# A change to a kernel

A Trainium2 kernel in raw Bass. Each change is traced through the code before it is run; then its result is given, and at the end why.

## The inputs

The reference program's inputs, by name, type and shape:

~~~text
x: float32 [32, 128, 256]
ctx_1024: float32 [32, 128, 256]
L0_xattn_igate_w: float32 [8, 768]
L0_xattn_igate_b: float32 [8]
L0_xattn_fgate_w: float32 [8, 768]
L0_xattn_fgate_b: float32 [8]
L0_xattn_out_w: float32 [256]
L0_ffn_gate_w: float32 [256, 8]
L0_ffn_w1: float32 [8, 256, 1024]
L0_ffn_b1: float32 [8, 1024]
L0_ffn_w2: float32 [8, 1024, 256]
L0_ffn_b2: float32 [8, 256]
~~~

## The kernel

This version passes the check below. Parts that the changes do not touch are left out, as marked.

~~~python
from contextlib import ExitStack
import concourse.bass as bass
from concourse import mybir
ALU = mybir.AluOpType
ACT = mybir.ActivationFunctionType
AX = mybir.AxisListType.X
F32 = mybir.dt.float32
F16 = mybir.dt.float16
BF16 = mybir.dt.bfloat16
I32 = mybir.dt.int32
P = 128
R = 2 * P
# ... lines 13 to 16 left out
class Chain:
# ... lines 18 to 21 left out
    def inc(self, ins):
        self.n += 1
        ins.then_inc(self.sem, 1)
# ... lines 25 to 31 left out
def build(nc, x, ctx_in, igate_w, igate_b, fgate_w, fgate_b, out_w, gate_w, w1, b1, w2, b2, out):
    NB, S, D = x.shape
    NH = igate_b.shape[0]
    DH = D // NH
    HG = P // DH
    KC = D // P
    NE, _, F = w1.shape
    FC = F // P
    SB = 4
# ... lines 41 to 67 left out
    with ExitStack() as ctx:
        def sb(name, shape, dt=F32):
            return ctx.enter_context(nc.sbuf_tensor(name, shape, dt))
        def sem(name):
            return ctx.enter_context(nc.semaphore(name))
# ... lines 73 to 76 left out
        xres = xbuf[:, 1, :, :]
# ... lines 78 to 84 left out
        work = sb("work", [P, SB, D])
# ... lines 86 to 91 left out
        ident_h = sb("ident_bf16", [P, P], BF16)
        never = sb("minus_big_above", [P, P], BF16)
# ... lines 94 to 99 left out
        outw = sb("out_w_rows", [P, D])
# ... lines 101 to 120 left out
        xT = sb("xf_halves_turned", [P, 2, SB, KC, P], F16)
# ... lines 122 to 131 left out
        gs = sb("gates", [P, SB, 2, NH])
        nabs = sb("minus_abs_f", [P, SB, NH])
        ex1 = sb("exp_f", [P, SB, NH])
        lsg = sb("log_sigmoid", [P, SB, NH])
# ... lines 136 to 149 left out
        mask = sb("chosen", [P, SB, NE], BF16)
# ... lines 151 to 155 left out
        fill = sb("expert_fill", [P, NE])
# ... lines 157 to 163 left out
        ps_s = ctx.enter_context(nc.psum_tensor("scores", [P, HG, 512], F32))
        ps_h = ctx.enter_context(nc.psum_tensor("pv", [P, 512], F32))
        ps_m = ctx.enter_context(nc.psum_tensor("gate_bank", [P, 512], F32))
        ps_x = ctx.enter_context(nc.psum_tensor("route_bank", [P, 512], F32))
        ps_t = ctx.enter_context(nc.psum_tensor("turn_bank", [P, 512], F32))
        ps_gate = ps_m[:, 0:G * 2].rearrange("p (j a h) -> p j a h", j=SB, a=2)
# ... lines 170 to 178 stand in the diff
        s_tl = sem("tiles_listed")
        s_ij = sem("tile_numbers")
        c_tl = Chain(sem("tile_list_steps"), 0)
        s_c0 = sem("zeroed")
# ... lines 183 to 189 left out
        s_xr = sem("x_residual_in")
        s_ctx = sem("ctx_in")
        s_w = [sem(f"weights_in{p}") for p in range(2)]
        s_hi = sem("weights_high")
        s_lo = sem("weights_low")
# ... lines 195 to 208 left out
        s_ho = sem("h_scaled")
        s_hw = sem("h_weighted")
# ... lines 211 to 213 left out
        s_te = sem("qk_high")
        s_ql = sem("qk_halves")
# ... lines 216 to 227 left out
        s_mld = sem("max_log_d_ready")
        s_en = sem("exp_minus_max_ready")
        s_ee = sem("decay_ready")
        s_s = sem("scores_ready")
        s_cm = sem("c_ready")
# ... lines 233 to 238 left out
        s_x1 = sem("x1_ready")
# ... lines 240 to 244 left out
        s_xl = sem("xf_halves")
# ... lines 246 to 250 left out
        s_rec = sem("records_ready")
        s_sc = sem("table_scattered")
        s_rf = sem("records_free")
        def number(step):
            return step[0] * 2 + step[1]
# ... lines 256 to 266 left out
        with nc.Block() as block:
            @block.sync
            def _(sp):
                sp.dma_start(xin[:, :, :], xs_dram[0]).then_inc(s_x, 16)
                sp.dma_start(ctxb[:, :, :], ctx_dram[0]).then_inc(s_ctx, 16)
                sp.dma_start(xres[:, :, :], xs_dram[0]).then_inc(s_xr, 16)
                sp.dma_start(gwr, gate_w.rearrange("(k p) e -> p k e", p=P)).then_inc(s_const, 16)
                sp.dma_start(outw[:, :], out_w.partition_broadcast(P)).then_inc(s_const, 16)
# ... lines 275 to 277 left out
                sp.sem_inc(s_held, 1)
# ... lines 279 to 287 left out
                def load_x(step):
                    g = number(step)
                    sp.wait_ge(s_qn, g * SB)
                    sp.sem_inc(s_held, 1)
                    sp.dma_start(xin[:, :, :], xs_dram[g]).then_inc(s_x, 16)
                def load_ctx(step):
                    g = number(step)
                    sp.wait_ge(s_tq, g * SB)
                    sp.sem_inc(s_held, 1)
                    sp.wait_ge(s_vc, g)
                    sp.sem_inc(s_held, 1)
                    sp.dma_start(ctxb[:, :, :], ctx_dram[g]).then_inc(s_ctx, 16)
                def write_xf(step):
                    g = number(step)
                    sp.wait_ge(s_xf, (g + 1) * SB)
                    sp.sem_inc(s_held, 1)
                    sp.dma_start(xf_step[g], xfn[:, :, :]).then_inc(s_xfo, 16)
                def write_x1(step):
                    g = number(step)
                    sp.wait_ge(s_x1, g + 1)
                    sp.sem_inc(s_held, 1)
                    sp.dma_start(out_dram[g], xres[:, :, :]).then_inc(s_xo, 16)
                def prologue(step, nxt):
                    weights(0, 0)
                    weights(0, 1)
                    load_x(nxt)
                    load_ctx(nxt)
                def body(last, step, nxt, after_next):
# ... lines 316 to 334 stand in the diff
                    if nxt is not None:
                        sp.wait_ge(s_lo, g * SB + 3)
                        sp.sem_inc(s_held, 1)
                        weights(g * 2 + 2, 0)
                    write_x1(step)
                run_steps(sp, prologue, body, write_xf)
# ... lines 341 to 345 left out
            def _(pool):
                pool.sem_inc(s_rf, 1)
                pool.sem_inc(s_xfo, 16)
# ... lines 349 to 354 left out
                for zero in (ident_h, never, pick, unpick):
# ... lines 356 to 365 left out
                pool.affine_select(out=never[:, :], in_=never[:, :], compare_op=ALU.is_ge, fill=-BIG,
                                   base=0, pattern=[[1, P]], channel_multiplier=-1).then_inc(s_cp, 1)
                pool.affine_select(out=ident_h[:, :], in_=ident_h[:, :], compare_op=ALU.not_equal, fill=1.0,
# ... lines 369 to 375 left out
                                           channel_multiplier=1).then_inc(s_pick[n], 1)
                for p in range(2):
                    pool.memset(vaug[:, p, :, :, DH:DH + 1], 1.0).then_inc(s_cp, 1)
                pool.iota(it_rev[:, :, :], [[0, SB], [-1, NE]], base=NE, channel_multiplier=0).then_inc(s_cp, 1)
# ... lines 380 to 395 stand in the diff
                    pool.sem_inc(s_held, 1)
                    for j in range(SB):
                        for k in range(2):
                            pool.indirect_dma_start(
                                table, bass.IndirectOffsetOnAxis(ap=sloti[:, j, k:k + 1], axis=0),
                                rec[:, j, k, :], None, bounds_check=TABLE - 1,
                                oob_is_err=False).then_inc(s_sc, 16)
# ... lines 403 to 410 stand in the diff
                    pool.wait_ge(s_pv, NSTEP * SB)
                    pool.iota(it_j, [[1, NT]], base=0, channel_multiplier=0).then_inc(s_ij, 1)
                    scatter(step)
                run_steps(pool, lambda step, nxt: None, body, epilogue)
            @block.scalar
            def _(act):
                act.preload_act_table_set("natural_log_exp_and_others")
                for o, gate in ((0, igate_w), (NH, fgate_w)):
                    for r in range(HG):
                        act.dma_start(wraw[o + KC * r:o + KC * r + KC, :], gate[r::HG, :]).then_inc(s_const, 16)
# ... lines 421 to 450 left out
                def log_sigmoid(step):
                    g = number(step)
                    act.wait_ge(s_na, g + 1)
                    c_ax.begin(g)
                    c_ax.link(act, act.activation(ex1[:, :, :], nabs[:, :, :], ACT.Exp))
                    act.activation(lsg[:, :, :], ex1[:, :, :], ACT.Ln, bias=1.0).then_inc(s_ln, 1)
                    c_ax.end()
                def exp_minus_max(step):
                    g = number(step)
                    act.wait_ge(s_mld, g + 1)
                    for j in range(SB):
                        ins = act.activation(
                            en[:, step[1], j, :].rearrange("p (u k) -> p k u", u=KC),
                            mld[:, j * NH:(j + 1) * NH].rearrange("p (k u) -> p k u", u=KC), ACT.Exp, scale=-1.0)
                    ins.then_inc(s_en, 1)
                def decay(step, j):
                    g = number(step)
                    for r in range(2):
                        act.wait_ge(s_ar, (g * SB + j) * 2 + r + 1)
                        act.activation(E[:, j, HG * r:HG * r + HG, :].rearrange("p c s -> p (c s)"), ps_t[:, :],
                                       ACT.Exp).then_inc(s_ee, 1)
                def weights_high(step, n):
                    g, half, q = number(step), n % 2, n // 2
                    act.wait_ge(s_w[half], (g * 2 + (q + 1)) * 16)
                    if half == 0:
                        dst = w1s[:, bass.ds(g, 1), 0, q, :].rearrange("p a f -> p (a f)")
                    else:
                        dst = w2s[:, bass.ds(g, 1), 0, q * (FC // 2):(q + 1) * (FC // 2), :].rearrange(
                            "p a c d -> p (a c d)")
                    act.activation(dst, stage[:, half, :], ACT.Copy, scale=W_SCALE).then_inc(s_hi, 1)
                def h_out(step, j, first=False):
                    g = number(step)
                    act.wait_ge(s_pv, g * SB + j + 1)
                    if j == 0 and not first:
                        act.wait_ge(s_x1, g)
                    h = ps_h[:, 0:NH * (DH + 1)].rearrange("p (h e) -> p h e", h=NH)
                    act.activation(Hs[:, j, :, :], h, ACT.Copy)
                    act.activation(work[:, j, :].rearrange("p (h e) -> p h e", h=NH), h[:, :, 0:DH],
                                   ACT.Square).then_inc(s_hev, 1)
                def h_guess(step):
                    c_ah.begin(number(step))
                    rsqrt_guess(hv[:, :], hln[:, :], hy[:, :], c_ah, s_hve, s_hy, number(step) + 1)
                    c_ah.end()
                def x1_guess(step):
                    c_al.begin(number(step))
                    rsqrt_guess(ve[:, :], lnv[:, :], rs[:, :], c_al, s_ve2, s_rs2, number(step) + 1)
                    c_al.end()
# ... lines 498 to 504 stand in the diff
                    act.activation(p2[:, :], m2[:, :], ACT.Exp, scale=1.0 / W_SCALE).then_inc(s_p2, 1)
                def prologue(step, nxt):
                    next_guess(step)
# ... lines 508 to 511 left out
                    log_sigmoid(step)
# ... lines 513 to 516 left out
                    for j in range(SB):
                        turned(nxt, j)
                    decay(step, 0)
# ... lines 520 to 561 stand in the diff
                    x1_normed(step)
                    xf_turned(step, 0)
                    xf_turned(step, 1)
                    second_gate(step)
                run_steps(act, prologue, body, epilogue)
            @block.tensor
            def _(pe):
# ... lines 569 to 571 left out
                def turn(step, j, first):
                    g = number(step)
                    pe.wait_ge(s_qn, g * SB + j + 1)
                    if not first:
                        pe.wait_ge(s_cm, (g - 1) * SB + 1)
                    for c in range(KC):
                        pe.transpose(ps_s[:, j, c * P:(c + 1) * P], normed[:, j, c * P:(c + 1) * P], ident[:, :])
                    for c in range(KC):
# ... lines 580 to 589 stand in the diff
                        first = j * NH + r * HG
                        pe.matmul(ps_t[:, :], parts[:, step[1], 0, :],
                                  pick[:, first:first + HG].unsqueeze(2).broadcast_to([3 * G, HG, P]),
                                  start=True, stop=False)
                        for u in range(HG):
                            pe.matmul(ps_t[:, u * P:(u + 1) * P],
                                      unpick[:, first + u:first + u + 1].broadcast_to([3 * G, P]),
# ... lines 597 to 606 stand in the diff
                        for c in range(2 * KC):
                            for n, (a, b) in enumerate(HALVES):
                                ins = pe.matmul(ps_m[:, j * 2 * NH:(j + 1) * 2 * NH], qkT[:, step[1], j, a, c, :],
                                                wg[:, b, c, :], start=(c == 0 and n == 0),
                                                stop=(c == 2 * KC - 1 and n == 2))
                    ins.then_inc(s_gt, 1)
# ... lines 613 to 621 left out
                def turn_max(step):
                    g = number(step)
                    pe.wait_ge(s_run, g + 1)
                    pe.sem_inc(s_held, 1)
                    pe.transpose(ps_ab, runs[0:G, 1, :], ident[0:G, 0:G]).then_inc(s_ab, 1)
                def scores(step, j):
                    g = number(step)
                    pe.wait_ge(s_cm, g * SB + j + 1)
                    for u in range(KC):
                        for n, (a, b) in enumerate(HALVES):
                            for k in range(HG):
                                r = slice(DH * k, DH * k + DH)
                                ins = pe.matmul(ps_s[:, k, u * P:(u + 1) * P], qkT[r, step[1], j, a, KC + u, :],
                                                qkT[r, step[1], j, b, u, :], start=(n == 0), stop=(n == 2))
                    ins.then_inc(s_s, 1)
                def times_v(step, j):
# ... lines 638 to 640 left out
                    for u in range(KC):
                        for k in range(HG):
                            h = u * HG + k
# ... lines 644 to 660 stand in the diff
                            for n, (a, b) in enumerate(HALVES):
                                ins = pe.matmul(ps_log[:, j, :], xT[:, a, j, c, :], gw[:, b, c, :],
                                                start=(c == 0 and n == 0), stop=(c == KC - 1 and n == 2))
                    ins.then_inc(s_lg, 1)
                def ranks(step):
# ... lines 666 to 668 left out
                    pe.matmul(ps_rank, tri_s[:, :], chosen, start=True, stop=False)
                    for d in range(1, SB):
                        pe.matmul(ps_rank[:, d * NE:], ones[:, :], chosen[:, 0:(SB - d) * NE], start=False,
                                  stop=(d == SB - 1))
                    for j in range(SB):
                        ins = pe.matmul(ps_tot, ones[:, :], mask[:, j, :], start=(j == 0), stop=(j == SB - 1))
                    ins.then_inc(s_rk, 1)
                def turn_weights():
                    pe.wait_ge(s_const, 16 * (2 * HG + 5))
                    for c in range(3 * KC):
                        ins = pe.transpose(ps_x[:, 16 * c:16 * c + 16], wraw[:, c * P:(c + 1) * P],
                                           ident[0:2 * NH, 0:2 * NH])
                    ins = pe.transpose(ps_x[:, 256:256 + NE * FC], b1raw, ident[0:NE * FC, 0:NE * FC])
                    ins.then_inc(s_wt, 1)
                def prologue(step, nxt):
# ... lines 684 to 686 left out
                    gates(step, True)
                    log_f_sum(step)
                    turn_a(step)
                    turn_max(step)
                    for j in range(SB):
                        turn(nxt, j, True)
# ... lines 693 to 734 stand in the diff
                run_steps(pe, prologue, body, epilogue)
            @block.vector
            def _(dve):
                for s, n in ((s_cm, 1), (s_hev, 2), (s_xl, 1)):
                    dve.sem_inc(s, n)
                dve.wait_ge(s_cp, 12)
                def refine(c, var, y, t):
                    c.link(dve, dve.tensor_tensor(t, y, y, ALU.mult))
                    c.link(dve, dve.scalar_tensor_tensor(out=t, in0=t, scalar=-0.5, in1=var, op0=ALU.mult, op1=ALU.mult))
                    c.link(dve, dve.scalar_tensor_tensor(out=y, in0=t, scalar=1.5, in1=y, op0=ALU.add, op1=ALU.mult))
                def stats(c, src, parts, mean_var, var_eps, ready):
# ... lines 746 to 748 left out
                    dve.sem_inc(s_held, 1)
# ... lines 750 to 752 left out
                    dve.tensor_scalar(var_eps[:, :], mean_var[:, :, 1], LN_EPS, None, ALU.add).then_inc(ready, 1)
# ... lines 754 to 757 left out
                def next_norm(step):
# ... lines 759 to 761 left out
                    dve.scalar_tensor_tensor(out=nb[:, :], in0=mv[:, :, 0], scalar=-1.0, in1=rs[:, :],
                                             op0=ALU.mult, op1=ALU.mult).then_inc(s_nb, 1)
                    c_dn.end()
                def centre_v(step):
                    ctx_h = ctxb[:, :, :].rearrange("p j (h e) -> p (j h) e", h=NH)
                    vs = vsum[:, :, :].rearrange("p j h -> p (j h)")
                    dve.wait_ge(s_ctx, (number(step) + 1) * 16)
                    dve.tensor_reduce(vs, ctx_h, AX, ALU.add).then_inc(s_vs, 1)
                    dve.wait_ge(s_vs, number(step) + 1)
                    v = vaug[:, step[1], :, :, :].rearrange("p j h e -> p (j h) e")[:, :, 0:DH]
                    dve.scalar_tensor_tensor(out=v, in0=vs.unsqueeze(2).broadcast_to([P, G, DH]), scalar=-1.0 / DH,
                                             in1=ctx_h, op0=ALU.mult, op1=ALU.add).then_inc(s_vc, 1)
                def q_low(step, j):
                    dve.wait_ge(s_te, number(step) * SB + j + 1)
                    hi, lo = (qkT[:, step[1], j, a, :, :].rearrange("p c t -> p (c t)") for a in range(2))
                    dve.tensor_tensor(lo, ps_s[:, j, :], hi, ALU.subtract).then_inc(s_ql, 1)
# ... lines 778 to 789 left out
                def log_f(step):
# ... lines 791 to 793 left out
                    dve.scalar_tensor_tensor(out=lsg[:, :, :], in0=f, scalar=0.0, in1=lsg[:, :, :], op0=ALU.min,
                                             op1=ALU.subtract).then_inc(s_ls, 1)
                def next_a(step):
# ... lines 797 to 799 left out
                    for r in range(3):
                        ins = dve.tensor_tensor(acol[:, r, :].rearrange("p (j h) -> p j h", j=SB), gs[:, :, 0, :],
                                                ps_cs.rearrange("p (j h) -> p j h", j=SB), ALU.subtract)
                    ins.then_inc(s_a, 1)
# ... lines 804 to 813 left out
                def split(step):
# ... lines 815 to 825 left out
                    dve.tensor_tensor(to[2 * G:, :, :], left[2 * G:, :, :], mid[2 * G:, :, :],
                                      ALU.subtract).then_inc(s_sp, 1)
                    c.end()
                def max_log_decay(step):
# ... lines 830 to 832 left out
                    dve.tensor_tensor(mld[:, :], csb[:, :], ps_ab, ALU.add).then_inc(s_mld, 1)
                    c_dg.end()
                def weights_low(step, n):
                    g, half, q = number(step), n % 2, n // 2
                    dve.wait_ge(s_hi, g * 4 + n + 1)
                    e, k = g, q
                    if half == 0:
                        hi, lo = (w1s[:, bass.ds(e, 1), a, k, :].rearrange("p a f -> p (a f)") for a in range(2))
                    else:
                        hi, lo = (w2s[:, bass.ds(e, 1), a, k * (FC // 2):(k + 1) * (FC // 2), :].rearrange("p a c d -> p (a c d)")
                                  for a in range(2))
                    dve.scalar_tensor_tensor(out=lo, in0=stage[:, half, :], scalar=W_SCALE, in1=hi, op0=ALU.mult,
                                             op1=ALU.subtract).then_inc(s_lo, 1)
                def c_of(step, j):
                    g = number(step)
                    dve.wait_ge(s_s, g * SB + j + 1)
                    dve.wait_ge(s_ee, (g * SB + j) * 2 + 2)
                    c = E[:, j, :, :].rearrange("p (k u) s -> p k (u s)", u=KC)
                    dve.scalar_tensor_tensor(out=c, in0=ps_s[:, :, 0:KC * P], scalar=QK_SCALE, in1=c,
                                             op0=ALU.mult, op1=ALU.mult).then_inc(s_cm, 1)
                def h_norm(step):
# ... lines 854 to 857 left out
                    sq = work[:, :, :].rearrange("p j (h e) -> p (j h) e", h=NH)
                    c.inc(dve.tensor_reduce(ssq[:, :], sq, AX, ALU.add))
                    rows = Hs[:, :, :, DH]
                    c.link(dve, dve.scalar_tensor_tensor(out=nrm[:, :, :], in0=rows, scalar=-1.0, in1=rows,
                                                         op0=ALU.mult, op1=ALU.max))
                    c.link(dve, dve.tensor_tensor(nrm[:, :, :], nrm[:, :, :], en[:, step[1], :, :], ALU.max))
                    n = nrm[:, :, :].rearrange("p j h -> p (j h)")
                    c.link(dve, dve.tensor_scalar(n, n, EPS, None, ALU.add))
                    c.link(dve, dve.reciprocal(rn[:, :], n))
                    c.link(dve, dve.tensor_tensor(hv[:, :], ssq[:, :], rn[:, :], ALU.mult))
# ... lines 868 to 874 stand in the diff
                    refine(c, hv[:, :], hy[:, :], ht[:, :])
# ... lines 876 to 889 stand in the diff
                    dve.wait_ge(s_x1, g + 1)
                    stats(c, xres[:, :, :], st, mv, ve, s_ve2)
                def x1_norm(step):
                    g, c = number(step), c_dl
                    dve.wait_ge(s_rs2, g + 1)
                    dve.scalar_tensor_tensor(out=nb[:, :], in0=mv[:, :, 0], scalar=-1.0, in1=rs[:, :],
                                             op0=ALU.mult, op1=ALU.mult).then_inc(s_xb, 1)
                def wide(ap):
                    return ap.unsqueeze(2).broadcast_to([P, SB, NE])
# ... lines 899 to 905 stand in the diff
                    c.link(dve, dve.tensor_reduce(m1[:, :], ps_log, AX, ALU.max))
                    c.link(dve, dve.tensor_tensor(dl[:, :, :], ps_log, wide(m1[:, :]), ALU.subtract))
                    c.link(dve, dve.scalar_tensor_tensor(out=key[:, :, :], in0=dl[:, :, :], scalar=0.0,
                                                         in1=revidx[:, :, :], op0=ALU.is_equal, op1=ALU.mult))
                    c.link(dve, dve.tensor_reduce(kmax[:, :], key[:, :, :], AX, ALU.max))
                    c.link(dve, dve.tensor_tensor(oh1[:, :, :], key[:, :, :], wide(kmax[:, :]), ALU.is_equal))
                    c.link(dve, dve.scalar_tensor_tensor(out=dl2[:, :, :], in0=oh1[:, :, :], scalar=-BIG,
                                                         in1=dl[:, :, :], op0=ALU.mult, op1=ALU.add))
# ... lines 914 to 916 left out
                    c.link(dve, dve.tensor_tensor(key[:, :, :], key[:, :, :], revidx[:, :, :], ALU.mult))
                    c.link(dve, dve.tensor_reduce(kmax[:, :], key[:, :, :], AX, ALU.max))
                    c.link(dve, dve.tensor_tensor(oh2[:, :, :], key[:, :, :], wide(kmax[:, :]), ALU.is_equal))
                    dve.tensor_tensor(mask[:, :, :], oh1[:, :, :], oh2[:, :, :], ALU.add).then_inc(s_mk, 1)
                def records(step):
                    g, c = number(step), c_dl
                    dve.wait_ge(s_rf, g + 1)
                    recf = rec[:, :, :, :].bitcast(F32)
                    dve.wait_ge(s_p2, g + 1)
                    c.link(dve, dve.tensor_scalar(den[:, :], p2[:, :], 1.0, None, ALU.add))
                    c.link(dve, dve.reciprocal(den[:, :], den[:, :]))
                    c.inc(dve.tensor_copy(recf[:, :, 0, 1], den[:, :]))
                    c.inc(dve.tensor_tensor(recf[:, :, 1, 1], den[:, :], p2[:, :], ALU.mult))
                    for k in range(2):
                        c.inc(dve.tensor_copy(rec[:, :, k, 0], tok[:, :]))
                    c.wait(dve)
                    dve.wait_ge(s_rk, g + 1)
                    c.inc(dve.tensor_scalar(tok[:, :], tok[:, :], float(SB * S), None, ALU.add))
                    c.link(dve, dve.tensor_tensor(rsum[:, :, :], ps_rank.rearrange("p (j e) -> p j e", j=SB),
                                                  fill[:, :].unsqueeze(1).broadcast_to([P, SB, NE]), ALU.add))
                    c.inc(dve.tensor_tensor(fill[:, :], fill[:, :], ps_tot, ALU.add))
                    for oh, t in ((oh1, tmp1), (oh2, tmp2)):
                        c.inc(dve.tensor_tensor(t[:, :, :], oh[:, :, :], rsum[:, :, :], ALU.mult))
                    c.wait(dve)
                    for k, t in enumerate((tmp1, tmp2)):
                        c.inc(dve.tensor_reduce(slotf[:, :, k], t[:, :, :], AX, ALU.add))
                    c.wait(dve)
                    dve.tensor_copy(sloti[:, :, :], slotf[:, :, :]).then_inc(s_rec, 1)
                    c.end()
                def constants():
# ... lines 947 to 961 left out
                    c_cd.link(dve, dve.scalar_tensor_tensor(out=wg[:, 1, :, :], in0=wgr[:, 0:2 * KC, :], scalar=W_SCALE,
                                                            in1=wg[:, 0, :, :], op0=ALU.mult, op1=ALU.subtract))
                    c_cd.link(dve, dve.tensor_scalar(gw[:, 0, :, :], gwr, W_SCALE, None, ALU.mult))
                    c_cd.link(dve, dve.scalar_tensor_tensor(out=gw[:, 1, :, :], in0=gwr, scalar=W_SCALE,
                                                            in1=gw[:, 0, :, :], op0=ALU.mult, op1=ALU.subtract))
                    dve.sem_inc(s_cd, 1)
                def prologue(step, nxt):
                    next_stats(step)
                    next_norm(step)
                    centre_v(step)
                    for j in range(SB):
                        q_low(step, j)
# ... lines 974 to 979 left out
                    running_max(step, True)
                    split(step)
                    max_log_decay(step)
# ... lines 983 to 1033 stand in the diff
                    x1_norm(step)
                    xf_low(step, 0)
                    xf_low(step, 1)
                    choose(step)
                    records(step)
                run_steps(dve, prologue, body, epilogue)
                one, c = slice(0, 1), c_tl
                big, small = slice(0, NE), slice(NE, NV)
# ... lines 1042 to 1044 left out
                c.link(dve, dve.tensor_tensor(cntf[:, big], fill[one, :], ebase[one, :], ALU.subtract))
                c.link(dve, dve.tensor_scalar(cnti[:, big], cntf[:, big], float(P - 1), None, ALU.add))
# ... lines 1047 to 1073 left out
                dve.tensor_tensor(rowi[:, :], rowf[:, :], jf[:, :], ALU.add).then_inc(s_tl, 1)
                c.link(dve, dve.tensor_tensor(exf[:, :], exf[:, :], pastf[:, :], ALU.add))
                dve.tensor_scalar(exi[:, :], exf[:, :], float(NE - 1), None, ALU.min).then_inc(s_tl, 1)
# ... lines 1077 to 1086 left out
        FQ = FC // 4
# ... lines 1088 to 1120 left out
        with nc.Block() as block:
            @block.sync
            def _(sp):
# ... lines 1124 to 1143 left out
            def _(pool):
                pool.sem_inc(s_af, FREE0)
                def gather(tr, ahead):
                    k = tr.slot(ahead)
                    pool.wait_ge(s_ig[k], tr.landed(ahead))
                    pool.sem_inc(s_held, 1)
# ... lines 1150 to 1153 left out
                def add_rows(tr):
                    k = tr.slot(-1)
                    for b in range(R // P):
                        pool.wait_ge(s_y, tr.t * 2 + (Y0 - 1 + b))
                        pool.sem_inc(s_held, 1)
                        pool.indirect_dma_start(out_rows, bass.IndirectOffsetOnAxis(ap=ids_s[:, k, b, 0:1], axis=0),
                                                yo[k][:, b, :], None, bounds_check=T - 1, oob_is_err=False,
                                                compute_op=ALU.add).then_inc(s_add, 16)
                    pool.wait_ge(s_add, tr.t * (16 * 2))
                    pool.sem_inc(s_af, 1)
# ... lines 1164 to 1175 left out
            def _(pe):
                def turn_rows(tr, ahead):
                    pe.wait_ge(s_gx[tr.slot(ahead)], tr.landed(ahead, 2))
                    for c in range(KC):
                        for b in range(tr.rows(ahead) // P):
                            ins = pe.transpose(ps_xt[:, c * R + b * P:c * R + b * P + P],
                                               xg[:, tr.slot(ahead), b, c * P:(c + 1) * P], ident[:, :])
                    ins.then_inc(s_xT, 1)
                def layer1(tr, expert, first):
                    for f in range(FC):
# ... lines 1186 to 1189 left out
                        for a, parts in ((0, (0, 1)), (1, (0,))):
                            for k in range(KC):
                                w = w1s[:, bass.ds(expert, 1), a, k, f * P:(f + 1) * P].rearrange("p a f -> p (a f)")
                                for b in parts:
                                    ins = pe.matmul(o, w, xh[:, tr.slot(0) % 2, b, k, 0:tr.rows(0)], start=(n == 0),
                                                    stop=(n == 3 * KC - 1))
                                    n += 1
                        if f % FQ == FQ - 1:
                            ins.then_inc(s_l1, 1)
                def layer2(tr, expert):
                    k = tr.slot(-1)
                    for f in range(FC):
                        if f % FQ == 0:
                            pe.wait_ge(s_hh, tr.t * 4 + (f // FQ - 3))
                        for n, (a, b) in enumerate(HALVES):
                            w = w2s[:, bass.ds(expert, 1), b, f, :].rearrange("p a d -> p (a d)")
                            for c in range(tr.rows(-1) // P):
                                ins = pe.matmul(ps_y[k % 2][:, c * D:(c + 1) * D],
# ... lines 1208 to 1210 left out
                    ins.then_inc(s_l2, 1)
                pe.sem_inc(s_l2, L20)
# ... lines 1213 to 1229 left out
            def _(act):
                act.preload_act_table_set("gelu_and_others")
                act.wait_ge(s_tl, 2)
                def turn(tr, first, left):
# ... lines 1234 to 1236 left out
                    for q in range(4):
# ... lines 1238 to 1240 left out
                        for n in range(FQ):
                            f = q * FQ + n
                            ins = act.activation(hf[:, f * R:f * R + tr.rows(0)],
                                                 ps_s[:, q, n * R:n * R + tr.rows(0)],
                                                 ACT.Gelu, bias=b1T[:, bass.ds(expert, 1), f], scale=1.0 / W_SCALE)
                        ins.then_inc(s_ge, 1)
                run_turns(act, turn)
            @block.vector
            def _(dve):
                dve.sem_inc(s_y, Y0)
                dve.wait_ge(s_tl, 2)
                dve.wait_ge(s_b2, 16)
                def split_rows(tr, ahead):
# ... lines 1254 to 1256 left out
                    hi, lo = (xh[:, tr.slot(ahead) % 2, w, :, 0:n] for w in range(2))
                    dve.tensor_copy(hi, src).then_inc(s_xhi, 1)
                    dve.wait_ge(s_xhi, tr.t + (ahead + 1))
                    dve.tensor_tensor(lo, src, hi, ALU.subtract).then_inc(s_xh, 1)
                def split_gelu(tr, q):
# ... lines 1262 to 1264 left out
                    hi, lo = (hh[tr.slot(0) % 2][:, a, q * FQ:(q + 1) * FQ, 0:tr.rows(0)] for a in range(2))
                    dve.tensor_copy(hi, src).then_inc(s_hhi, 1)
                    dve.wait_ge(s_hhi, tr.t * 4 + (q + 1))
                    dve.tensor_tensor(lo, src, hi, ALU.subtract).then_inc(s_hh, 1)
                def gate_rows(tr, expert):
# ... lines 1270 to 1272 left out
                    for b in range(tr.rows(-1) // P):
                        dve.scalar_tensor_tensor(
                            out=yo[k][:, b, :], in0=ps_y[k % 2][:, b * D:(b + 1) * D], scalar=1.0 / W_SCALE,
                            in1=b2r[:, bass.ds(expert, 1), :].rearrange("p a d -> p (a d)"), op0=ALU.mult,
                            op1=ALU.add).then_inc(s_yb, 1)
                    for b in range(tr.rows(-1) // P):
                        dve.wait_ge(s_yb, tr.t * 2 + (b - 1))
                        dve.tensor_scalar(yo[k][:, b, :], yo[k][:, b, :], ids_s[:, k, b, 1:2].bitcast(F32), None,
                                          ALU.mult).then_inc(s_y, 1)
                    if tr.rows(-1) < R:
                        dve.sem_inc(s_yb, 1)
                        dve.wait_ge(s_y, tr.t * 2 + (Y0 - 1))
                        dve.sem_inc(s_y, 1)
# ... lines 1286 to 1319 left out
~~~

## The check

Each version is built for the chip and then run in the instruction-level simulator with its race detector on. The run must end, and the outputs must be finite and agree with the reference within bounds. A version can fail by a data race, a semaphore race, a deadlock, NaN or inf, wrong values, a read of memory that it has not written, or a refusal by the build. The simulator fills memory that was never written with NaN and refuses most reads of bytes that still belong to an earlier tile. The race detector takes semaphore waits and drains, with what follows from them, as order. Queue order serves between TensorE's matmuls and transposes, except in the row-tile case below; on another engine it does not order a compute instruction's write after an earlier compute instruction's read, whatever the distance. It also counts as data races, when nothing orders them, two engines on one PSUM bank and 32-partition quadrant, reads included; two matmuls from different row tiles of one tiling mode into one bank and quadrant; and two Pool instructions in which different Q7 cores both read or both write the same 16 partitions, the cores being counted from each operand's start partition. A wait on an engine's compute instruction covers its earlier compute instructions. Most reads of SBUF or PSUM bytes last written under another tensor's name are refused, padding included.

## Change 1, to the kernel above

~~~diff
--- before.py
+++ after.py
@@ -170,9 +170,9 @@
         ps_cs = ps_m[:, 64:64 + G]
         ps_aT = ps_m[0:3 * G, 128:128 + P]
         ps_ab = ps_m[:, 256:256 + G]
-        ps_log = ps_x[:, 0:SB * NE].rearrange("p (j e) -> p j e", j=SB)
-        ps_rank = ps_x[:, 64:64 + SB * NE]
-        ps_tot = ps_x[:, 128:128 + NE]
+        ps_log = ps_m[:, 320:320 + SB * NE].rearrange("p (j e) -> p j e", j=SB)
+        ps_rank = ps_m[:, 384:384 + SB * NE]
+        ps_tot = ps_m[:, 448:448 + NE]
         s_held = sem("held")
         s_const = sem("const_in")
         s_b2 = sem("b2_in")
@@ -316,19 +316,18 @@
                     g = number(step)
                     if after_next is not None:
                         load_x(after_next)
-                    if last is not None:
-                        write_xf(last)
+                        load_ctx(after_next)
+                    if last is not None:
                         sp.wait_ge(s_lo, g * SB)
                         sp.sem_inc(s_held, 1)
                         weights(g * 2, 1)
+                        write_xf(last)
                         sp.wait_ge(s_xo, g * 16)
                         sp.sem_inc(s_held, 1)
                         sp.dma_start(xres[:, :, :], xs_dram[g]).then_inc(s_xr, 16)
                     sp.wait_ge(s_lo, g * SB + 1)
                     sp.sem_inc(s_held, 1)
                     weights(g * 2 + 1, 0)
-                    if after_next is not None:
-                        load_ctx(after_next)
                     sp.wait_ge(s_lo, g * SB + 2)
                     sp.sem_inc(s_held, 1)
                     weights(g * 2 + 1, 1)
@@ -380,16 +379,6 @@
                 pool.iota(it_base[:, :], [[T, NE]], base=0, channel_multiplier=0).then_inc(s_cp, 1)
                 pool.iota(it_tok[:, :], [[S, SB]], base=0, channel_multiplier=1).then_inc(s_cp, 1)
                 pool.wait_ge(s_tab, 16)
-                def x1_of(step):
-                    g = number(step)
-                    pool.wait_ge(s_ho, g + 1)
-                    pool.sem_inc(s_held, 1)
-                    pool.tensor_tensor(work[:, :, :], work[:, :, :],
-                                       outw[:, :].unsqueeze(1).broadcast_to([P, SB, D]), ALU.mult).then_inc(s_hw, 1)
-                    pool.wait_ge(s_hw, g + 1)
-                    pool.wait_ge(s_xr, (g + 1) * 16)
-                    pool.sem_inc(s_held, 1)
-                    pool.tensor_tensor(xres[:, :, :], xres[:, :, :], work[:, :, :], ALU.add).then_inc(s_x1, 1)
                 def scatter(step):
                     g = number(step)
                     pool.wait_ge(s_rec, g + 1)
@@ -403,8 +392,6 @@
                     pool.wait_ge(s_sc, (g + 1) * (2 * SB * 16))
                     pool.sem_inc(s_rf, 1)
                 def body(last, step, nxt, after_next):
-                    if nxt is not None:
-                        x1_of(step)
                     if last is not None:
                         scatter(last)
                 def epilogue(step):
@@ -498,7 +485,7 @@
                 def xf_turned(step, r):
                     g = number(step)
                     act.wait_ge(s_xt, g * (SB // 2) + r + 1)
-                    act.activation(xT[:, 0, 2 * r:2 * r + 2, :, :].rearrange("p j c t -> p (j c t)"), ps_x[:, :],
+                    act.activation(xT[:, 0, 2 * r:2 * r + 2, :, :].rearrange("p j c t -> p (j c t)"), ps_t[:, :],
                                    ACT.Copy).then_inc(s_xe, 1)
                 def second_gate(step):
                     act.wait_ge(s_m2, number(step) + 1)
@@ -520,42 +507,42 @@
                     decay(step, 1)
                 def body(last, step, nxt, after_next):
                     decay(step, 2)
+                    if nxt is not None:
+                        log_sigmoid(nxt)
                     decay(step, 3)
-                    if nxt is not None:
-                        log_sigmoid(nxt)
                     h_out(step, 0, last is None)
                     if last is not None:
-                        weights_high(last, 3)
                         x1_guess(last)
                     h_out(step, 1)
                     if last is not None:
+                        weights_high(last, 3)
                         x1_normed(last)
-                    weights_high(step, 0)
                     h_out(step, 2)
                     if last is not None:
                         xf_turned(last, 0)
+                    h_out(step, 3)
                     if after_next is not None:
                         next_guess(after_next)
                         c_an.end()
-                    h_out(step, 3)
+                    weights_high(step, 0)
                     if last is not None:
                         xf_turned(last, 1)
-                    weights_high(step, 1)
                     if nxt is not None:
                         exp_minus_max(nxt)
                     if after_next is not None:
                         next_normed(after_next, False)
+                    h_guess(step)
                     if nxt is not None:
                         decay(nxt, 0)
-                    h_guess(step)
-                    weights_high(step, 2)
-                    if last is not None:
-                        second_gate(last)
+                    weights_high(step, 1)
                     if after_next is not None:
                         for j in range(SB):
                             turned(after_next, j)
+                    if last is not None:
+                        second_gate(last)
                     if nxt is not None:
                         decay(nxt, 1)
+                    weights_high(step, 2)
                 def epilogue(step):
                     weights_high(step, 3)
                     x1_guess(step)
@@ -580,10 +567,12 @@
                         ins = pe.transpose(ps_s[:, j, (KC + c) * P:(KC + c + 1) * P],
                                            ctxb[:, j, c * P:(c + 1) * P], ident[:, :])
                     ins.then_inc(s_tq, 1)
-                def decay_args(step, j):
+                def decay_args(step, j, routed=None):
                     g = number(step)
                     if j == 0:
                         pe.wait_ge(s_sp, g * 2 + 2)
+                    if routed is not None:
+                        pe.wait_ge(s_xl, number(routed) * (SB // 2) + SB // 2 + 1)
                     for r in range(2):
                         if not (isinstance(g, int) and g * SB + j + r == 0):
                             pe.wait_ge(s_ee, (g * SB + j) * 2 + r)
@@ -597,10 +586,12 @@
                                       parts[:, step[1], 1, :], start=False, stop=False)
                         pe.matmul(ps_t[:, :], ident_h[:, :], never[:, :].unsqueeze(1).broadcast_to([P, HG, P]),
                                   start=False, stop=True).then_inc(s_ar, 1)
-                def gates(step, first):
+                def gates(step, first, routed=None):
                     g = number(step)
                     if not first:
                         pe.wait_ge(s_mld, g)
+                    if routed is not None:
+                        pe.wait_ge(s_rec, number(routed))
                     pe.wait_ge(s_cd, 1)
                     pe.wait_ge(s_ql, g * SB + SB)
                     for j in range(SB):
@@ -644,17 +635,25 @@
                             ins = pe.matmul(ps_h[:, h * (DH + 1):(h + 1) * (DH + 1)], E[:, j, k * KC + u, :],
                                             vaug[:, step[1], j, h, :], start=True, stop=True)
                     ins.then_inc(s_pv, 1)
-                def turn_xf(step, r):
-                    g = number(step)
+                def keep_busy(n):
+                    for _ in range(n):
+                        pe.matmul(ps_x[:, :], ident_h[:, :], never[:, :].unsqueeze(1).broadcast_to([P, HG, P]),
+                                  start=True, stop=True)
+                def turn_xf(step, r, after):
+                    g = number(step)
+                    if r == 0:
+                        pe.wait_ge(s_ee, (number(after) * SB + SB) * 2)
                     pe.wait_ge(s_xf, g * SB + 2 * r + 2)
                     pe.wait_ge(s_xl, g * (SB // 2) + r + 1)
                     for j in range(2):
                         for c in range(KC):
-                            ins = pe.transpose(ps_x[:, (j * KC + c) * P:(j * KC + c + 1) * P],
+                            ins = pe.transpose(ps_t[:, (j * KC + c) * P:(j * KC + c + 1) * P],
                                                xfn[:, 2 * r + j, c * P:(c + 1) * P], ident[:, :])
                     ins.then_inc(s_xt, 1)
-                def logits(step):
-                    g = number(step)
+                def logits(step, gates_of=None):
+                    g = number(step)
+                    if gates_of is not None:
+                        pe.wait_ge(s_mld, number(gates_of) + 1)
                     pe.wait_ge(s_xl, g * (SB // 2) + SB // 2 + 1)
                     for j in range(SB):
                         for c in range(KC):
@@ -693,42 +692,55 @@
                     decay_args(step, 0)
                     decay_args(step, 1)
                 def body(last, step, nxt, after_next):
+                    scores(step, 0)
                     decay_args(step, 2)
                     if nxt is not None:
-                        gates(nxt, False)
-                    scores(step, 0)
+                        gates(nxt, False, last if not (last is not None and isinstance(last[0], int)
+                                                       and number(last) == 0) else None)
+                    keep_busy(2)
                     decay_args(step, 3)
                     scores(step, 1)
+                    keep_busy(2)
                     times_v(step, 0)
                     if nxt is not None:
                         log_f_sum(nxt)
+                    keep_busy(2)
                     scores(step, 2)
+                    keep_busy(2)
                     times_v(step, 1)
                     if nxt is not None:
                         turn_a(nxt)
+                    keep_busy(2)
                     scores(step, 3)
+                    keep_busy(2)
                     times_v(step, 2)
-                    if last is not None:
-                        turn_xf(last, 0)
                     if nxt is not None:
                         turn_max(nxt)
+                    keep_busy(2)
+                    if last is not None:
+                        turn_xf(last, 0, step)
                     times_v(step, 3)
-                    if last is not None:
-                        turn_xf(last, 1)
-                    if nxt is not None:
-                        decay_args(nxt, 0)
-                    if last is not None:
-                        logits(last)
+                    keep_busy(2)
+                    if last is not None:
+                        turn_xf(last, 1, step)
+                        keep_busy(2)
+                        logits(last, nxt)
+                    keep_busy(2)
                     if after_next is not None:
                         for j in range(SB):
                             turn(after_next, j, False)
+                    keep_busy(2)
+                    if nxt is not None:
+                        decay_args(nxt, 0, last)
                     if last is not None:
                         ranks(last)
                     if nxt is not None:
+                        keep_busy(2)
                         decay_args(nxt, 1)
+                        keep_busy(2)
                 def epilogue(step):
-                    turn_xf(step, 0)
-                    turn_xf(step, 1)
+                    turn_xf(step, 0, step)
+                    turn_xf(step, 1, step)
                     logits(step)
                     ranks(step)
                 pe.sem_inc(s_lg, 1)
@@ -868,7 +880,7 @@
                     c.link(dve, dve.scalar_tensor_tensor(out=hv[:, :], in0=hv[:, :], scalar=1.0 / DH, in1=rn[:, :],
                                                          op0=ALU.mult, op1=ALU.mult))
                     dve.tensor_scalar(hv[:, :], hv[:, :], LN_EPS, None, ALU.add).then_inc(s_hve, 1)
-                def h_scaled(step, last):
+                def h_scaled(step):
                     g, c = number(step), c_dh
                     sq = work[:, :, :].rearrange("p j (h e) -> p (j h) e", h=NH)
                     dve.wait_ge(s_hy, g + 1)
@@ -876,14 +888,16 @@
                     c.link(dve, dve.tensor_tensor(hy[:, :], hy[:, :], rn[:, :], ALU.mult))
                     h = Hs[:, :, :, :].rearrange("p j h e -> p (j h) e")[:, :, 0:DH]
                     dve.tensor_tensor(sq, h, hy[:, :].unsqueeze(2).broadcast_to([P, G, DH]), ALU.mult).then_inc(s_ho, 1)
-                    if last:
-                        dve.wait_ge(s_ho, g + 1)
-                        dve.tensor_tensor(work[:, :, :], work[:, :, :],
-                                          outw[:, :].unsqueeze(1).broadcast_to([P, SB, D]), ALU.mult).then_inc(s_hw, 1)
-                        dve.wait_ge(s_hw, g + 1)
-                        dve.wait_ge(s_xr, (g + 1) * 16)
-                        dve.tensor_tensor(xres[:, :, :], xres[:, :, :], work[:, :, :], ALU.add).then_inc(s_x1, 1)
                     c.end()
+                def h_weighted(step):
+                    dve.wait_ge(s_ho, number(step) + 1)
+                    dve.tensor_tensor(work[:, :, :], work[:, :, :],
+                                      outw[:, :].unsqueeze(1).broadcast_to([P, SB, D]), ALU.mult).then_inc(s_hw, 1)
+                def x1_of(step):
+                    g = number(step)
+                    dve.wait_ge(s_hw, g + 1)
+                    dve.wait_ge(s_xr, (g + 1) * 16)
+                    dve.tensor_tensor(xres[:, :, :], xres[:, :, :], work[:, :, :], ALU.add).then_inc(s_x1, 1)
                 def x1_stats(step):
                     g, c = number(step), c_dl
                     c.begin(g)
@@ -899,7 +913,7 @@
                 def xf_low(step, r):
                     dve.wait_ge(s_xe, number(step) * (SB // 2) + r + 1)
                     hi, lo = (xT[:, a, 2 * r:2 * r + 2, :, :].rearrange("p j c t -> p (j c t)") for a in range(2))
-                    dve.tensor_tensor(lo, ps_x[:, :], hi, ALU.subtract).then_inc(s_xl, 1)
+                    dve.tensor_tensor(lo, ps_t[:, :], hi, ALU.subtract).then_inc(s_xl, 1)
                 def choose(step):
                     g, c = number(step), c_dl
                     dve.wait_ge(s_lg, g + 2)
@@ -983,51 +997,52 @@
                     for j in range(SB):
                         q_low(nxt, j)
                 def body(last, step, nxt, after_next):
+                    c_of(step, 0)
                     if nxt is not None:
                         gate_bias(nxt)
-                    c_of(step, 0)
+                        centre_v(nxt)
+                    c_of(step, 1)
                     if nxt is not None:
                         log_f(nxt)
-                    c_of(step, 1)
                     if last is not None:
                         x1_stats(last)
+                    c_of(step, 2)
                     if nxt is not None:
                         next_a(nxt)
-                    c_of(step, 2)
-                    if last is not None:
+                    if last is not None:
+                        weights_low(last, 3)
                         x1_norm(last)
-                        weights_low(last, 3)
+                    c_of(step, 3)
                     if nxt is not None:
                         running_max(nxt, False)
-                    c_of(step, 3)
-                    if nxt is not None:
                         split(nxt)
-                        centre_v(nxt)
-                    weights_low(step, 0)
-                    if last is not None:
-                        xf_low(last, 0)
                     if after_next is not None:
                         next_stats(after_next)
                     if nxt is not None:
                         max_log_decay(nxt)
-                    if last is not None:
-                        xf_low(last, 1)
+                    weights_low(step, 0)
+                    if last is not None:
+                        xf_low(last, 0)
                     if after_next is not None:
                         next_norm(after_next)
                     h_norm(step)
+                    if last is not None:
+                        xf_low(last, 1)
+                    h_scaled(step)
                     weights_low(step, 1)
+                    h_weighted(step)
                     if last is not None:
                         choose(last)
-                    h_scaled(step, nxt is None)
                     if after_next is not None:
-                        for j in range(2):
-                            q_low(after_next, j)
+                        q_low(after_next, 0)
+                        q_low(after_next, 1)
+                    x1_of(step)
+                    if after_next is not None:
+                        q_low(after_next, 2)
+                        q_low(after_next, 3)
+                    if last is not None:
+                        records(last)
                     weights_low(step, 2)
-                    if after_next is not None:
-                        for j in range(2, SB):
-                            q_low(after_next, j)
-                    if last is not None:
-                        records(last)
                 def epilogue(step):
                     weights_low(step, 3)
                     x1_stats(step)
~~~

### Trace

1. Hunks in order.
   - PSUM views: `ps_log`, `ps_rank`, `ps_tot` move from bank `ps_x` to bank `ps_m`, columns 320, 384, 448.
   - Sync body: `load_ctx(after_next)` goes early, `write_xf(last)` after `weights(g * 2, 1)`.
   - Pool: `x1_of` leaves. `work`, `outw`, `xres`, `s_hw`, `s_x1` go to DVE.
   - ACT: `xf_turned` reads `ps_t`, and the body is reordered.
   - PE: `decay_args` gains a wait on `s_xl`, `gates` on `s_rec`, `turn_xf` on `s_ee` and `logits` on `s_mld`. `turn_xf` writes `ps_t`, `keep_busy` writes `ps_x`, and `scores(step, 0)` becomes the first item of `body`.
   - DVE: `h_weighted` and `x1_of` are separate, `xf_low` reads `ps_t`, and the body is reordered.

2. Columns of `ps_m`. The tensors `ps_s` (HG banks) plus four single banks fit in 8, and `decay` covers the heads in two halves of HG, which is consistent with HG=4, NH=8, KC=2, G=32. `ps_gate` is 0:64, `ps_cs` 64:96, `ps_aT` 128:256, `ps_ab` 256:288. The old views had `ps_rank` at 64 and `ps_tot` at 128, so SB*NE is at most 64, and 320, 384 and 448 do not overlap. Every accumulation group printed for this bank finishes inside its own PE function, so no `start=True` clears another open group.

3. Who orders the shared bank `ps_m`? At body s, `gates(s+1)` waits for `s_mld` >= s+1 and `s_rec` >= s-1. `records(s-2)` raises `s_rec` to s-1, and it is the last reader of `ps_rank` from body s-1. For s=1 the extra wait is skipped, and no records exist yet. `logits(s-1)` waits for `s_mld` >= s+2, after the `ps_ab` read. In the body without `nxt`, its `s_xl` wait is for a DVE instruction later than the previous `max_log_decay`, so that closes too. The lines that open `ranks` are left out; `ps_log` and `ps_rank` shared a bank before as well.

4. In the first `nc.Block()`, `ps_t` now has two uses. `turn_xf(last, 0, step)` waits for `s_ee` >= (4s+4)*2, so all eight exponentials of step s have read it. For r=1 the wait is `s_xl` >= 2(s-1)+2; with the initial increment of 1, that is `xf_low(last, 0)` done. `decay_args(nxt, 0, last)` then waits for 2(s-1)+3, which is `xf_low(last, 1)` done. DVE reads only after `s_xe`, so ACT and DVE do not meet in the bank. This use is ordered, the epilogue included.

5. `keep_busy` writes `ps_x` from `ident_h` and `never`, in the same operand shapes as the last matmul of `decay_args`. The first call follows `gates`, whose `pe.wait_ge(s_cd, 1)` is met after the constants chain. The lines that read the turned weights are left out of that chain. No printed line reads the dummy product in the loop.

6. What is lost when `scores(step, 0)` moves to the front? `scores` holds one wait, `pe.wait_ge(s_cm, g * SB + j + 1)`, and writes `ps_s[:, k, u * P:(u + 1) * P]` for k=0..3, that is, all four banks. Before the change it followed `gates(nxt, False)`, whose line is `pe.wait_ge(s_ql, g * SB + SB)` for g=s+1. That wait says that DVE has finished `q_low(s+1, 0..3)`, which reads `ps_s[:, j, :]`. Now `scores` is issued before it.

7. Is the first trip closed by something else? In the PE prologue `turn(1, j, True)` fills `ps_s` for j=0..3, then `decay_args(0, 0)` and `decay_args(0, 1)` run, and then body 0 starts with `scores(0, 0)`, needing `s_cm` >= 1. DVE gave that 1 at its very start by `dve.sem_inc(s, n)`, so this wait orders nothing. `decay_args(0, 1)` with r=1 waits for `s_ee` >= 3. On ACT, the first half of `decay(0, 1)` lies behind `turned(1, 0..3)`, so ACT's reads of `ps_s` are finished. DVE's reads come after ACT's: `q_low` waits for `s_te`, then subtracts from `ps_s[:, j, :]`. Nothing that PE has waited for follows `q_low(1, 3)`. The waits in `decay_args` are on `s_sp` (the split of step 0, before it on DVE) and `s_ee` (ACT, whose `decay` waits only for `s_ar`). The read and the matmul write are unordered.

8. Could a middle trip differ? At s=2, `turn(3, j)` is issued late in body 1. `scores(2, 0)` needs `s_cm` >= 9, reached by `c_of(1, 3)` (1 + 8). On DVE that lies well before `q_low(3, 0)` to `q_low(3, 3)`, and `x1_of(step)` even stands between q_low 1 and 2. `ranks` depends on `choose`, which also comes before them. The `s_ee` wait in `decay_args(2, 1)` reaches only ACT's `turned(3, 3)`. So the hole repeats on every body that has a `nxt`. In the last body there is no such turn to protect.

9. The effect: PE writes columns 0:256 of banks 0 to 3 over the turned q while DVE may still be subtracting from them. The same bytes and the same bank and quadrants are involved, across two engines. The Trainium skill's PSUM page says that a TensorE write and a VectorE read of one bank and quadrant at once is a collision, and it asks for a semaphore guard by bank. The low halves of q could come out wrong too, but the race is met first.

10. Remaining places, for deadlock. The chain `weights_low(step, 1)` <- `weights_high(step, 1)` <- `decay(nxt, 0)` <- `decay_args(nxt, 0, last)` <- `logits` and `turn` needs only earlier DVE items (`xf_low(last, 1)`, `max_log_decay`) and ACT's `next_normed`. `h_scaled` needs `h_guess`, which is placed before `decay(nxt, 0)`. On sync, `load_ctx` needs `centre_v(nxt)`, second group in the DVE body, and `weights(g * 2, 1)` needs `weights_low(last, 3)`. No cycle appears.

11. `centre_v(nxt)` overwrites the `vaug` parity that `times_v(last, 3)` read. `c_of(step, 0)` comes before it and waits for `s_s` from `scores(step, 0)`, later in the PE queue, so it is covered. The moved DVE `x1_of` waits for `s_hw` and `s_xr` as Pool did.

12. Weighing: one fault, present on the first body. The `s_ql` wait that stood in front of `scores(step, 0)` now stands behind it, leaving DVE's `q_low(nxt, ...)` reads of `ps_s` unordered with PE's writes. The forecast is a data race reported by the detector; wrong values would be the second consequence, and deadlock looks unlikely.

Verdict before the run: it fails with a data race (chance of passing: 5 in 100).

### Result

The version failed with a data race.

~~~text
PsumBankConflict: PSUM bank conflict (core 0): PE WRITE(scores) and the earlier DVE READ(scores) both use PSUM bank 0, partitions 0-31, and nothing orders them: the earlier instruction is DVE instruction #61 and engine PE is only synchronized with DVE instructions through #60.
Prior Instruction I-3670 : DVE TensorTensor wait:S[qk_high]>=5 out=[dt.float16@q_and_k_halves_set+4608:[[8192, 128], [1, 512]]] in=[dt.float32@scores_set:[[2048, 128], [1, 512]], dt.float16@q_and_k_halves_set+4096:[[8192, 128], [1, 512]]] op=AluOpType.subtract  update:S[qk_halves]++1
Current Instruction I-1437 :  PE Matmult wait:S[c_ready]>=1 out=[dt.float32@scores_set:[[2048, 128], [1, 128]]] in=[dt.float16@q_and_k_halves_set:[[8192, 32], [1, 128]], dt.float16@q_and_k_halves_set+256:[[8192, 32], [1, 128]]] start_tensor_calc=True stop_tensor_calc=False tile_size=(32, 128) tile_position=(0, 0) 
~~~

## Trying a fix

Step 7 found it: the DVE subtract waiting for `qk_high` >= 5 is `q_low(1, 0)`, and the PE matmul waiting for `c_ready` >= 1 is `scores(0, 0)`. PE is ordered through DVE #60, one short of #61. The `s_ql` guard must precede `scores(step, 0)`.

~~~diff
--- before.py
+++ after.py
@@ -693,4 +693,6 @@
                     decay_args(step, 1)
                 def body(last, step, nxt, after_next):
+                    if nxt is not None:
+                        pe.wait_ge(s_ql, number(nxt) * SB + SB)
                     scores(step, 0)
                     decay_args(step, 2)
~~~

The wait counts all four `q_low(nxt, j)`, each behind ACT's `s_te`, so both readers of `ps_s` are finished. Those subtractions stand in DVE's prologue or previous body and need no PE work of this body, so no cycle arises. The last body has no such turn. The remaining risk is a hidden fault in the moved `ps_t`, `ps_m` or `ps_x` uses, whose traced guards hold, or in left-out lines. Chance of passing: 85 in 100.

The patched version passed the check.

The run confirms that the wait closes the reported pair and that no cycle or second fault shows in the check; the patched version was not run on a chip. The patch cures the fault. It gives up the overlap of `scores(step, 0)` with `q_low(nxt, j)`, which was the race itself, and keeps the moved order. As PE works through its queue in order, the wait also holds back `decay_args(step, 2)`, which needs no `q_low(nxt, j)` and stood ahead of this wait before the change. The same wait inside `gates(nxt, ...)` now adds nothing in the loop. No run tested the other hunks alone.

## Why change 1 failed

The rule that decides is in the check, and the Trainium skill's PSUM page agrees: engines must be kept apart by bank and quadrant. Before the change, `gates(nxt, False)` stood ahead of `scores(step, 0)` and lent it a wait for all four `q_low` of the next step. On a chip an overlap would raise `PSUM_COLLISION` and spoil reads, and an early matmul would overwrite rows still to be read. No run on a chip shows whether the two accesses meet.

The trace in hindsight. The forecast was right, for the right cause. Steps 6 and 7 decide the case, and they hold: the first names the lost `s_ql` wait, the second shows why the waits left in front of `scores(0, 0)` do not replace it. Step 8's later trip recounts correctly: 9 is the initial 1 plus 8 `c_of` increments; no message shows it. The patched version keeps the moved `ps_m` and `ps_t` views, the sync order and the DVE `x1_of`, and passes, so the check found no fault in what steps 3, 4, 10 and 11 traced, though no run tested those hunks alone. Steps 3 and 5 met left-out lines, the head of `ranks` and the readers of the turned weights, and said so.

To carry over. When a PE block is moved ahead of another, list the waits it inherited from that neighbour and check whether those still in front of it order the same accesses. A wait that an initial increment meets, such as `s_cm` >= 1, orders nothing after that increment, and on a later trip the count may be reached before the reads in question. Where no remaining wait, direct or through another engine, covers another engine's accesses to the PSUM bank and quadrant, add one.
